# A change to a kernel

A Trainium2 kernel in raw Bass. Each change is traced through the code before it is run; then its result is given, and at the end why.

## The kernel

This version passes the check below. Parts that the changes do not touch are left out, as marked.

~~~python
from contextlib import ExitStack
import numpy as np
import concourse.bass as bass
from concourse import mybir
F32 = mybir.dt.float32
BF16 = mybir.dt.bfloat16
F16 = mybir.dt.float16
I32 = mybir.dt.int32
ALU = mybir.AluOpType
ACT = mybir.ActivationFunctionType
AX = mybir.AxisListType.X
ENG = mybir.EngineType
P = 128
D = 64
HEADS = 4
HD = D // HEADS
K = 5
SLOTS = 5
# ... lines 19 to 21 left out
CH = 7
SUBS = 5
EE_A, EE_B = 3, 2
AHEAD = 2
SUM_SLOTS = SLOTS - 1
BEHIND = 2
# ... lines 28 to 34 stand in the diff
EPS = 1e-5
def program(nc, x, edges, dst, W1l, b1, W1r, W2l, b2, W2r, Wq, bq, Wk, bk, We, be, Wv, bv, edge_attr, out):
    N = x.shape[0]
    E = dst.shape[0]
    NB = -(-N // P)
    FULL = N // P
    REST = N - FULL * P
    GE = P * K
    G = E // GE
    TURNS = G // SLOTS
    BIG = TURNS // SUBS
    RING = SUBS * SLOTS
    CHUNKS = NB // CH
    WIDE = TURNS // 15 * 15
    ZEROED = NB // (BIG - 1)
    GC = TURNS
    GS = G - GC
    SUM_RING = SUBS * SUM_SLOTS
# ... lines 53 to 63 left out
    with ExitStack() as ctx:
# ... lines 65 to 68 left out
        def sem(name):
            return ctx.enter_context(nc.semaphore(name))
        node_x1 = sb("node_x1", [P, NB, 2 * D + 1], F32)
        node_x = node_x1[:, :, 0:2 * D]
        node_h = sb("node_h", [P, NB, 2 * D], F32)
# ... lines 74 to 78 left out
        kv = sb("kv", [P, SLOTS, K, 2 * D], F32)
# ... lines 80 to 83 left out
        at = EE_A * 2 * PAIRS * D
# ... lines 85 to 96 left out
        kqe = attention_space[:, K * P // 2:].rearrange("p (k f) -> p k f", k=K)
        attrT = sb("attrT", [P, PAIRS, P], F32)
        score = sb("score", [P, K * HEADS], F32)
        clipped = sb("clipped", [P, K * HEADS], F32)
        message = sb("message", [P, SLOTS, K, D], F32)
        def as_hots(tile, first, count=K):
# ... lines 103 to 111 left out
        def spare(count, dt=F32):
            spare_at[0] += count
            assert spare_at[0] <= SLOTS * K * D
            part = late[:, spare_at[0] - count:spare_at[0]]
# ... lines 116 to 121 left out
        rows = spare(D + 1)
        at = EE_A * 2 * PAIRS * D + tiles_a * K * D + NB * ROWS
# ... lines 124 to 127 left out
        assert at + P <= NB * ROW // 2 and kv_at + (SUBS - 1) * P <= SLOTS * K * 2 * D and SUBS == K
        after_h = node_h[:].rearrange("p b f -> p (b f)")
        hot32 = after_h[:, 0:SLOTS * K * P].rearrange("p (u k n) -> p u k n", u=SLOTS, k=K)
        at = SLOTS * K * P
        hot32_x = after_h[:, at:at + K * P].rearrange("p (k n) -> p k n", k=K)
        at += K * P
        hotT_x = after_h[:, at:at + K * P // 2].bitcast(BF16).rearrange("p (k n) -> p k n", k=K)
        at += K * P // 2
        q_block_x = after_h[:, at:at + ROW // 2].bitcast(BF16)
        at += ROW // 2
        edge_ids = after_h[:, at:at + SLOTS * K * P].bitcast(I32).rearrange("p (u e) -> p u e", u=SLOTS)
        at += SLOTS * K * P
        hotT = after_h[:, at:at + SLOTS * K * P // 2].bitcast(BF16).rearrange("p (u k e) -> p u k e", u=SLOTS, k=K)
        at += SLOTS * K * P // 2
# ... lines 142 to 148 stand in the diff
        mid = between[:, CH * 4 * D:CH * 5 * D].rearrange("p (i f) -> p i f", i=CH)
        assert 2 * D == P and CH * 5 * D <= K * NB * W // 2
        total = sb("total", [P, 2, CH], F32)
        raw_queries = message[:].rearrange("p u k d -> p (u k d)")[:, 0:3 * CH * D].rearrange("p (a i f) -> p a i f", a=3, i=CH)
        assert 3 * CH <= SLOTS * K
# ... lines 154 to 161 left out
        assert 10 * D <= CH * 2 * D
# ... lines 163 to 180 left out
        at = 3 * (G + 1)
        irow = later[:, at:at + 4 * G].bitcast(I32).rearrange("p (m g) -> p m g", m=4)
        at += 4 * G
        before = later[:, at:at + G + 1].bitcast(I32)
# ... lines 185 to 195 left out
        table = sb("table", [1, G + QUERIES + 8], I32)
# ... lines 197 to 205 left out
        ps_query = (ps_q, ps_kv[:, 512:1024], ps_e, ps_kv[:, 0:512], ps_sum)
        ps_node = [bank[:, K * D:(K + 1) * D] for bank in ps_query]
        assert len(ps_query) == SLOTS and QUERIES + 1 < SLOTS
        ps_main = [bank[:, half * (D + 1):(half + 1) * (D + 1)] for bank in (ps_sum, ps_q) for half in range(2)]
        ps_extra = ps_hot32[:, 0:D]
# ... lines 211 to 213 left out
        at = 2 * (D + 1)
# ... lines 215 to 220 left out
        weight = ps_t[:, 0:K * HEADS]
        kq = ps_t[:, 64:64 + K * D].rearrange("p (k f) -> p k f", k=K)
# ... lines 223 to 225 left out
        assert sum(count for _, count, _ in kvq_parts) == CH
# ... lines 227 to 233 left out
        for c in range(-1, CHUNKS + 1):
            two_order += [("normed", c - 1, half) for half in range(2) if 0 <= c - 1]
            two_order += [("rows", c + 1, half) for half in range(2) if c + 1 < CHUNKS]
        def two_use(kind, c, half):
            at = two_order.index((kind, c, half))
# ... lines 239 to 244 stand in the diff
        wT = sem("wT")
        w_ready = sem("w_ready")
        setup = sem("setup")
        span_ready = sem("span_ready")
# ... lines 249 to 259 left out
        def hold(engine):
            engine.nop(nofuse=True)
        class Pass:
            def __init__(self, name):
# ... lines 264 to 266 left out
                self.step = sem(f"{name}_step")
                self.added = sem(f"{name}_added")
                if name != "att":
                    self.x_hot, self.x_summed, self.x_added = (sem(f"{name}_x_{n}") for n in ("hot", "summed", "added"))
                    self.pair_hot, self.counted, self.copied = (sem(f"{name}_{n}") for n in ("pair_hot", "counted", "copied"))
                    self.rows, self.row_hot, self.row_summed = (sem(f"{name}_{n}") for n in ("rows", "row_hot", "row_summed"))
                    self.o_got, self.o_hot, self.o_summed, self.o_added, self.o_step = (
                        sem(f"{name}_o_{n}") for n in ("got", "hot", "summed", "added", "step"))
# ... lines 275 to 281 stand in the diff
                    self.scored = sem("att_scored")
                    self.clipped = sem("att_clipped")
                    self.weight = sem("att_weight")
                    self.message = sem("att_message")
        class Stage:
            def __init__(self, name, layer=False, table=False, norm=False):
# ... lines 288 to 290 left out
                if table:
# ... lines 292 to 298 left out
        class Extra:
            def __init__(self):
                self.apart, self.hot_c = sem("x_apart"), sem("x_hot_c")
                self.query = sem("x_query")
                self.hot32, self.summed, self.added = sem("x_hot32"), sem("x_summed"), sem("x_added")
        sum_x, sum_h, att, extra = Pass("sx"), Pass("sh"), Pass("att"), Extra()
# ... lines 305 to 315 left out
        def counted_words(engine, turn, n):
            _, words = nc.values_load_multi_w_load_instructions(
                counted_table[0:1, bass.ds(turn + SUBS, n)],
                engines=[engine], min_val=0, max_val=2**31 - 1,
                skip_runtime_bounds_check_because="any word is one of the table's, which are not negative")
            return [((w >> 15) & 127, (w >> 8) & 127, (w >> 1) & 127, w & 1) for w in words]
        def sum_words(engine, turn, ahead, n):
            _, words = nc.values_load_multi_w_load_instructions(
                sum_table[0:1, bass.ds(turn * SUM_SLOTS + (BEHIND + 1 - ahead), n)],
                engines=[engine], min_val=0, max_val=2**31 - 1,
                skip_runtime_bounds_check_because="any word is one of the table's, which are not negative")
            return [(w & 65535, (w >> 16) & 127, w >> 23) for w in words]
        def group_words(engine, turn, ahead, n):
            _, words = nc.values_load_multi_w_load_instructions(
                table[0:1, bass.ds(turn * SLOTS + (QUERIES + 1 - ahead), n)],
# ... lines 331 to 336 stand in the diff
                tiles_at.setdefault(2 * s + (2 if k < 2 else 3), []).append((s, k))
        copied_at = {2 * s + 4: s for s in range(SUBS)}
        turned_at = {EE_A: (0, 1, 2), EE_B: (0, 2)}
        made_at = {EE_A: (1, 2, 3), EE_B: (2, 3)}
# ... lines 341 to 344 left out
        def block_at(b):
            return nc.s_assert_within(
                b, 0, NB - 1, skip_runtime_bounds_check_because="blocks come from destinations below N, by the table")
        def over_features(a):
            return a.rearrange("p (i o) -> p i o", o=1).to_broadcast([P, CH, D])
        @block.sync
        def _(sp):
# ... lines 352 to 361 left out
            for i, b in enumerate((b1, b2)):
                sp.dma_start(bias[:, i, :], b.rearrange("(o d) -> o d", o=1).to_broadcast([P, D])).then_inc(w_landed, 16)
            def store_rows(d, view, tile, parts):
                with sp.Fori(0, CHUNKS) as c:
                    sp.wait_ge(d.ready, c * parts + parts)
                    sp.dma_start(view[:, bass.ds(c * CH, CH), :], tile[:, bass.ds(c * CH, CH), :]).then_inc(d.stored, 16)
            def load_sources(part, ring, landed, slots, first_group):
                sp.wait_ge(ids_in, 16 * landed)
                first, end = PARTS[part]
                sp.dma_start(src_ids[:, first * slots:end * slots, :],
                             edges_v[:, bass.ds(ring * (SUBS * slots) + (first_group + first * slots), (end - first) * slots), 0:K]).then_inc(ids_in, 16)
            def load_destinations(first, count):
                sp.dma_start(dst_ids[:, bass.ds(first * K, count * K)].rearrange("p (g k) -> p g k", g=count),
                             edges_v[:, bass.ds(first, count), K:2 * K]).then_inc(dst_in, 16)
            def load_edges(ring):
                load_destinations(ring * SUM_RING + GC, SUM_RING)
                load_destinations(ring * SUBS, SUBS)
                sp.dma_start(counted_src[:, bass.ds(ring * (SUBS * K), SUBS * K)].rearrange("p (g k) -> p g k", g=SUBS),
                             edges_v[:, bass.ds(ring * SUBS, SUBS), 0:K]).then_inc(dst_in, 16)
            def load_attr(e, per):
                sp.dma_start(attr[:, 0:per, 0:K * D], attr_v[:, bass.ds(e, per), :]).then_inc(attr_in, 16)
            def feed_sums(p, phase, first_e, per):
# ... lines 384 to 396 left out
                with sp.Fori(0, BIG - 2) as T:
                    if not phase:
# ... lines 399 to 402 left out
                if not phase:
                    sp.wait_ge(dst_in, 16 * 3 * BIG)
                    sp.dma_start(dst_ids[:, G * K:].rearrange("p (g k) -> p g k", g=AHEAD), edges_v[:, 0:AHEAD, K:2 * K]).then_inc(dst_in, 16)
                for T in (BIG - 2, BIG - 1):
                    for j in range(SUBS):
                        refill(j, T, (T + 1) % BIG, T + 1, T * SUBS + j + 1 < TURNS, not (phase and T == BIG - 1))
                if phase:
                    for part in range(len(PARTS)):
# ... lines 411 to 449 stand in the diff
            sp.wait_ge(be_stored, 16)
            for i in range(2 * PAIRS):
                sp.dma_start(be_parts[0:SPLIT, i, :], be_dram).then_inc(be_landed, 16)
            load_sources(1, 0, 1, SUM_SLOTS, GC)
# ... lines 454 to 457 left out
            feed_sums(sum_h, 1, EE_A * TURNS, EE_B)
            store_rows(d_kvq, kv_rows_v, node_h, len(kvq_parts))
            feed_attention(att)
            with sp.Fori(0, CHUNKS - 1) as c:
                sp.wait_ge(d_end.normed, c + 1)
                sp.dma_start(out_full[:, bass.ds(c * CH, CH), :], node_x[:, bass.ds(c * CH, CH), D:2 * D]).then_inc(d_end.stored, 16)
            sp.wait_ge(d_end.normed, CHUNKS)
            sp.dma_start(out_full[:, (CHUNKS - 1) * CH:FULL, :], node_x[:, (CHUNKS - 1) * CH:FULL, D:2 * D]).then_inc(d_end.stored, 16)
            sp.dma_start(out[FULL * P:N, :], node_x[0:REST, FULL, D:2 * D]).then_inc(d_end.stored, 16)
            sp.wait_ge(d_end.stored, 16 * (CHUNKS + 1))
        @block.gpsimd
        def _(pool):
# ... lines 470 to 483 left out
            def gather(p, through, phase, table_rows, into, width):
# ... lines 485 to 488 left out
                def beyond_windows(T, j):
                    skipped, _, _, some = counted_words(ENG.Pool, T * SUBS + j, 1)[0]
                    with pool.If(some):
                        pool.wait_ge(p.number, T * NUMBERS + NUMBERS)
                        pool.wait_ge(p.o_added, skipped * NB + 1)
                        hold(pool)
                        for k in range(K):
                            row_gather(into[:, SLOTS, k, 0:width], ring_src[:, j * K + k:j * K + k + 1], p.o_got)
                def ring(T, first_slots_free, slots):
                    for j in range(SUBS):
                        for part, (first, _) in enumerate(PARTS):
                            if j == first:
                                pool.wait_ge(ids_in, T * (16 * len(PARTS)) + 16 * (phase * BIG * len(PARTS) + part + 1))
                        for u in range(slots):
# ... lines 503 to 509 stand in the diff
                                if first_slots_free and at == min(beyond_at):
                                    pool.wait_ge(table_ready, 1)
                                beyond_windows(T, beyond_at[at])
                            for k in range(K):
                                row_gather(into[:, at % SLOTS, k, 0:width], src_ids[:, at, k:k + 1], p.got[at % SLOTS])
                if phase == 2:
                    with pool.Fori(0, BIG) as T:
                        ring(T, False, SLOTS)
                elif phase:
# ... lines 519 to 524 left out
            def scale(c, d):
                pool.wait_ge(d.rooted, c + 1)
                z = node_x[:, c * CH:(c + 1) * CH, D:2 * D]
                nc.gpsimd.tensor_tensor(z, z, over_features(std[:, c * CH:(c + 1) * CH]), ALU.mult).then_inc(d.normed, 1)
# ... lines 529 to 553 left out
        def _(pe):
# ... lines 555 to 559 left out
            for i in range(3):
                last = nc.tensor.transpose(ps_t[0:D, 512 + i * D:512 + (i + 1) * D], w_in[:, 4 + i, :], ident[0:D, 0:D])
            last.then_inc(wT, 1)
# ... lines 563 to 583 left out
            def sum_pairs(p, phase, first_e, per, nodes, width, rows_there, there):
# ... lines 585 to 611 left out
                def sum_beyond(T, s):
                    skipped, _, _, some = counted_words(ENG.PE, T * SUBS + s, 1)[0]
# ... lines 614 to 622 left out
                with pe.Fori(0, BIG) as T:
                    for j in range(SUBS):
                        t = T * SUBS + j
                        words = sum_words(ENG.PE, t, 0, SUM_SLOTS)
                        for u in range(SUM_SLOTS):
                            at = j * SUM_SLOTS + u
                            before, first, more = words[u]
# ... lines 630 to 660 left out
            def layer_one(d):
                def turn(c):
                    pe.wait_ge(d.meant, c + 1)
                    for half, (first, end, bank) in enumerate(one_banks[c % 2]):
                        if c >= 2:
                            pe.wait_ge(d.copied, 2 * (c - 2) + half + 1)
                        turn_blocks(node_x, c, first, end, bank, d.turned)
# ... lines 668 to 680 left out
            def layer_two(d, kvq):
                def turn(kind, c):
                    if kind == "rows":
                        pe.wait_ge(d.meant, c + 1)
                    else:
                        pe.wait_ge(d.normed, c + 1)
                    for half, (first, end) in enumerate(HALVES):
                        at, bank = two_use(kind, c, half)
                        if at >= 3:
                            pe.wait_ge(d.copied, at - 2)
                        if kind == "rows":
                            turn_blocks(node_h, c, first, end, bank, d.turned)
                        else:
                            turn_blocks(node_x, c, first, end, bank[0:D], d.turned, slice(D, 2 * D))
                def multiply(c):
                    pe.wait_ge(d.copied, two_use("rows", c, 1)[0] + 1)
# ... lines 697 to 713 left out
                for c in range(CHUNKS):
                    multiply(c)
                    if c > 0:
                        turn("normed", c - 1)
                    if c + 1 < CHUNKS:
                        turn("rows", c + 1)
                    if c > 0:
                        keys_values_queries(c - 1)
                turn("normed", CHUNKS - 1)
                keys_values_queries(CHUNKS - 1)
            def query_rows(to, turned, block_rows):
                for k in range(K):
                    for s in range(SPLIT):
                        mm = nc.tensor.matmul(to[:, k * D:(k + 1) * D], turned[:, k, :], block_rows[:, s * D:(s + 1) * D],
# ... lines 728 to 738 stand in the diff
                nc.tensor.matmul(ps_query[u][:, 0:1], ones16[:], zeros16[:, 0:1], start=False, stop=True).then_inc(p.query, 1)
            def sum_messages(to, one_hots, messages):
                for k in range(K):
# ... lines 742 to 755 stand in the diff
                        pe.wait_ge(p.message, g + SLOTS)
# ... lines 757 to 765 stand in the diff
                with pe.Fori(0, TURNS - 1) as t:
                    turn(t, False)
# ... lines 768 to 774 stand in the diff
            layer_one(d_one)
            sum_pairs(sum_h, 1, EE_A * TURNS, EE_B, node_h, D, d_one.ready, CHUNKS)
            layer_two(d_two, d_kvq)
            attend(att, extra)
        @block.scalar
        def _(act):
# ... lines 781 to 785 left out
            nc.scalar.dma_start(node_x[:, 0:FULL, D:2 * D], x_full).then_inc(x_in, 16)
            nc.scalar.dma_start(node_x[0:REST, FULL, D:2 * D], x_rest).then_inc(x_in, 16)
# ... lines 788 to 795 left out
            def square(c, d, into):
                act.wait_ge(d.centred, c + 1)
                nc.scalar.activation(into, node_x[:, c * CH:(c + 1) * CH, D:2 * D], ACT.Square).then_inc(d.squared, 1)
# ... lines 799 to 801 left out
            def layer_two(d, kvq):
# ... lines 803 to 810 left out
                def keys_and_values(c):
                    act.wait_ge(kvq.product, c + 1)
                    for first, count, part in kvq_parts:
                        nc.scalar.copy(node_h[:, c * CH + first:c * CH + first + count, :],
                                       part[:, 0:count * 3 * D].rearrange("p (i f) -> p i f", i=count)[:, :, 0:2 * D]).then_inc(kvq.ready, 1)
# ... lines 816 to 828 left out
            def edge_tiles(p, first_e, per, parts_before):
                def copy_counts(T, s):
                    if s == 0:
                        act.wait_ge(p.rows, T + 1)
# ... lines 833 to 844 left out
                with act.Fori(0, BIG) as T:
                    for part, (first, end) in enumerate(PARTS):
# ... lines 847 to 862 left out
                        nc.scalar.dma_start(ee_v[:, bass.ds(T * (SUBS * per) + (first_e + first * per), (end - first) * per), :],
                                            ee_out[part][:, 0:(end - first) * per, :]).then_inc(ee_stored, 16)
            edge_tiles(sum_x, 0, EE_A, 0)
            layer_one(d_one)
            edge_tiles(sum_h, EE_A * TURNS, EE_B, BIG * len(PARTS))
# ... lines 868 to 870 left out
            p, x = att, extra
            def block_edges(apart, into, ids, b, done, count, ready):
                nc.scalar.activation(apart, ids, ACT.Square, bias=opposite[:, bass.ds(b, 1)]).then_inc(done, 1)
                act.wait_ge(done, count)
# ... lines 875 to 889 stand in the diff
                        hold(act)
# ... lines 891 to 910 stand in the diff
            nc.scalar.activation(unused[:], zero[:], ACT.Sqrt)
            for c in range(CHUNKS):
                square(c, d_end, squares[:, c * CH:(c + 1) * CH, :])
                if c > 0:
# ... lines 915 to 917 left out
        def _(dve):
            v = nc.vector
            class Steps:
                def __init__(self, s, base=0):
                    self.s, self.base, self.n = s, base, 0
                def link(self, ins):
                    ins.then_inc(self.s, 1)
# ... lines 925 to 936 stand in the diff
                for _ in range(FREE):
                    v.engine_nop().then_inc(p.summed, 1)
                for _ in range(K):
                    v.engine_nop().then_inc(p.counted, 1)
                for one in (p.copied, p.rows, p.o_added):
                    v.engine_nop().then_inc(one, 1)
            for _ in range(SLOTS - 1):
                v.engine_nop().then_inc(att.message, 1)
            v.memset(node_x[:, FULL, :], 0.0).then_inc(consts, 1)
            v.memset(node_x[:, 0:FULL, 0:D], 0.0)
            v.memset(degree[:], 0.0)
            v.memset(node_x1[:, :, 2 * D:], 1.0)
# ... lines 949 to 983 left out
            v.engine_nop().then_inc(w_ready, 1)
# ... lines 985 to 1023 left out
            def one_hot(g, b, into):
                return v.scalar_tensor_tensor(into, dst_ids[:, bass.ds(g * K, K)].rearrange("p (k o) -> p k o", o=1).to_broadcast([P, K, P]),
                                              base[:, bass.ds(b, 1)], columns.rearrange("p (o n) -> p o n", o=1).to_broadcast([P, K, P]),
                                              ALU.subtract, ALU.is_equal)
# ... lines 1028 to 1059 left out
            def beyond_window(p, T, s, nodes, count_edges):
                skipped, _, _, some = counted_words(ENG.DVE, T * SUBS + s, 1)[0]
# ... lines 1062 to 1087 left out
            def add_windows(p, T, which, last_add, nodes, count_edges):
                words = counted_words(ENG.DVE, T * SUBS - SUBS, SUBS)
# ... lines 1090 to 1098 left out
            def further(p, word, g, nodes, count_edges):
                before, first, more = word
# ... lines 1101 to 1113 left out
            def sum_ring(p, T, nodes, count_edges):
                ring_numbers(p, T)
                for j in range(SUBS):
                    t = T * SUBS + j
                    words = sum_words(ENG.DVE, t, BEHIND + 1, SUM_SLOTS + 2 * BEHIND + 1)
                    for u in range(SUM_SLOTS):
# ... lines 1120 to 1126 left out
                        if at % 2:
                            dve.wait_ge(p.hot, g + 1)
                            added = add_two(p, words[u:u + 2], at - 3, T * (SUM_RING // 2) + at // 2 + 1, nodes, count_edges)
# ... lines 1130 to 1137 left out
            def sum_pairs(p, nodes, count_edges, destinations_follow):
# ... lines 1139 to 1155 left out
                words = sum_words(ENG.DVE, TURNS, BEHIND + 1, BEHIND + 1)
# ... lines 1157 to 1161 left out
                added = add_two(p, words[1:], 2, GS // 2 + 1, nodes, count_edges)
# ... lines 1163 to 1167 left out
                for which in range(2):
                    add_windows(p, BIG, which, added, nodes, count_edges)
                    added = v.engine_nop()
            def mean(c, d, nodes):
                sums = nodes[:, c * CH:(c + 1) * CH, 0:D]
                v.tensor_tensor(sums, sums, over_features(degree[:, c * CH:(c + 1) * CH]), ALU.mult).then_inc(d.meant, 1)
            def centre(c, d):
# ... lines 1175 to 1177 left out
                v.scalar_tensor_tensor(z, over_features(total[:, c % 2]), -1.0 / D, z, ALU.mult, ALU.add).then_inc(d.centred, 1)
            def variance(c, d, squared):
                of = var[:, c * CH:(c + 1) * CH]
                dve.wait_ge(d.squared, c + 1)
                v.tensor_reduce(of, squared, AX, ALU.add).then_inc(d.spread, 1)
                dve.wait_ge(d.spread, c + 1)
                v.tensor_scalar(of, of, 1.0 / D, EPS, ALU.mult, ALU.add).then_inc(d.var, 1)
            def inverse_root(c, d):
                dve.wait_ge(d.std, c + 1)
                of = std[:, c * CH:(c + 1) * CH]
                v.reciprocal(of, of).then_inc(d.rooted, 1)
# ... lines 1189 to 1197 left out
            for c in range(CHUNKS):
                h = node_h[:, c * CH:(c + 1) * CH, D:2 * D]
                dve.wait_ge(d_one.product, c + 1)
                v.tensor_tensor(h, products_in(one_products[c % 2]), bias[:, 0:1, :].to_broadcast([P, CH, D]), ALU.add).then_inc(d_one.read, 1)
# ... lines 1202 to 1217 left out
            for c in range(CHUNKS):
                z = node_x[:, c * CH:(c + 1) * CH, D:2 * D]
                dve.wait_ge(d_two.product, c + 1)
                v.tensor_tensor(z, z, products_in(ps_q), ALU.add).then_inc(d_two.read, 1)
# ... lines 1222 to 1230 left out
            st.link(v.tensor_copy(columns, iota[:]))
            dve.wait_ge(split_done, CHUNKS)
            dve.wait_ge(d_kvq.stored, 16 * CHUNKS)
            hold(dve)
# ... lines 1235 to 1296 stand in the diff
                if c > 0:
                    variance(c - 1, d_end, squares[:, (c - 1) * CH:c * CH, :])
                if c > 1:
                    inverse_root(c - 2, d_end)
# ... lines 1301 to 1303 left out
def kernel(**inputs):
    import concourse.bacc as bacc
    from concourse.bass_utils import run_bass_kernel_spmd as run
    E = inputs["src"].shape[0]
    ids = [np.asarray(inputs[n]).reshape(E // (P * K), P, K) for n in ("src", "dst")]
    arrays = {"x": inputs["x"], "edges": np.concatenate(ids, axis=2), "dst": inputs["dst"]}
# ... lines 1310 to 1324 left out
~~~

## The check

Each version is built for the chip and then run in the instruction-level simulator with its race detector on. The run must end, and the outputs must be finite and agree with the reference within bounds. A version can fail by a data race, a semaphore race, a deadlock, NaN or inf, wrong values, a read of memory that it has not written, or a refusal by the build. The simulator fills memory that was never written with NaN and refuses most reads of bytes that still belong to an earlier tile. The race detector takes semaphore waits and drains, with what follows from them, as order. Queue order serves between TensorE's matmuls and transposes, except in the row-tile case below; on another engine it does not order a compute instruction's write after an earlier compute instruction's read, whatever the distance. It also counts as data races, when nothing orders them, two engines on one PSUM bank and 32-partition quadrant, reads included; two matmuls from different row tiles of one tiling mode into one bank and quadrant; and two Pool instructions in which different Q7 cores both read or both write the same 16 partitions, the cores being counted from each operand's start partition. A wait on an engine's compute instruction covers its earlier compute instructions. Most reads of SBUF or PSUM bytes last written under another tensor's name are refused, padding included.

## Change 1, to the kernel above

~~~diff
--- before.py
+++ after.py
@@ -28,7 +28,8 @@
 WINDOW_HOTS, WINDOWS_SUMMED = 1, (3, 7)
 FREE = SLOTS - 1
 QUERIES = 3
-QUERIED = 1
+QUERIED = 5
+PREPARED = 1
 W = 10
 NUMBERS = 4
 PARTS = ((0, 3), (3, 5))
@@ -142,7 +143,11 @@
         q_block = after_h[:, at:at + SLOTS * ROW // 2].bitcast(BF16).rearrange("p (u f) -> p u f", u=SLOTS)
         at += SLOTS * ROW // 2
         apart, apart_x = after_h[:, at:at + K * P], after_h[:, at + K * P:at + 2 * K * P]
-        assert at + 2 * K * P <= NB * 2 * D
+        at += 2 * K * P
+        LISTED = G + QUERIES + 8
+        block_list = after_h[0:1, at:at + LISTED].bitcast(I32)
+        row_list = after_h[0:1, at + LISTED:at + 2 * LISTED].bitcast(I32)
+        assert at + 2 * LISTED <= NB * 2 * D
         squares = after_h[:, NB * D:].rearrange("p (b f) -> p b f", b=NB)
         stage = between[:, 0:CH * 2 * D].rearrange("p (i f) -> p i f", i=CH)
         stageT = between[:, CH * 2 * D:CH * 4 * D].rearrange("p (i f) -> p i f", i=CH)
@@ -239,6 +244,7 @@
             first, end = HALVES[half]
             return at, two_banks[at % 3][:, 0:(end - first) * P]
         x_in = sem("x_in")
+        lists_ready = sem("lists_ready")
         w_landed = sem("w_landed")
         dst_landed = sem("dst_landed")
         consts = sem("consts")
@@ -275,7 +281,8 @@
                     self.number = sem(f"{name}_number")
                 else:
                     self.ee = [sem(f"att_ee{i}") for i in range(len(PARTS))]
-                    self.ids = [sem(f"att_ids{u}") for u in range(SLOTS)]
+                    self.ids = [sem(f"att_ids{i}") for i in range(len(PARTS))]
+                    self.keyed, self.reduced = sem("att_keyed"), sem("att_reduced")
                     self.apart = sem("att_apart")
                     self.hot_c = sem("att_hot_c")
                     self.query = sem("att_query")
@@ -331,6 +338,16 @@
                 engines=[engine], min_val=0, max_val=2**31 - 1,
                 skip_runtime_bounds_check_because="any word is one of the table's, which are not negative")
             return [(w & 65535, (w >> 16) & 127, w >> 23) for w in words]
+        def listed(engine, words, turn, ahead, n, least, most):
+            _, values = nc.values_load_multi_w_load_instructions(
+                words[0:1, bass.ds(turn * SLOTS + (QUERIES + 1 - ahead), n)],
+                engines=[engine], min_val=least, max_val=most,
+                skip_runtime_bounds_check_because="the lists hold blocks of nodes and the rows' places, by the table")
+            return values
+        def split_word(w):
+            return w & 65535, (w >> 16) & 127, w >> 23
+        def raw_words(engine, turn, ahead, n):
+            return listed(engine, table, turn, ahead, n, 0, 2**31 - 1)
         tiles_at = {}
         for s in range(SUBS):
             for k in range(K):
@@ -411,39 +428,40 @@
                         load_sources(part, 0, 2 * (2 * BIG) + part, SLOTS, 0)
             def feed_attention(p):
                 sp.wait_ge(d_kvq.stored, 16 * CHUNKS)
-                def load_ids(g, u):
-                    sp.dma_start(edge_ids[:, u, :], dst[bass.ds(g * GE, GE)].rearrange("(o e) -> o e", o=1).to_broadcast([P, GE])).then_inc(p.ids[u], 16)
-                def reload_ids(g, u):
-                    sp.wait_ge(p.hot_c, g + 2)
-                    load_ids(g + SLOTS, u)
+                def load_ids(t, part):
+                    first, end = PARTS[part]
+                    sp.dma_start(edge_ids[:, first:end, :].rearrange("p u e -> p (u e)"),
+                                 dst[bass.ds((t * SLOTS + first) * GE, (end - first) * GE)].rearrange("(o e) -> o e", o=1).to_broadcast([P, (end - first) * GE])
+                                 ).then_inc(p.ids[part], 16)
+                def reload_ids(t, part):
+                    sp.wait_ge(p.hot_c, t * SLOTS + (PARTS[part][1] - SLOTS + PREPARED))
+                    load_ids(t, part)
                 def products(t, part):
                     first, end = PARTS[part]
                     sp.wait_ge(p.message, t * SLOTS + end)
                     sp.dma_start(ee_in[:, first:end].rearrange("p u k f -> p u (k f)"),
                                  ee_v[:, bass.ds(t * SLOTS + first, end - first), :]).then_inc(p.ee[part], 16)
-                def turn(t, ids):
-                    for u in range(SLOTS):
-                        if u < ids:
-                            reload_ids(t * SLOTS + (u + QUERIES), (u + QUERIES) % SLOTS)
-                        for part, (_, end) in enumerate(PARTS):
-                            if u + 1 == end:
-                                products(t + 1, part)
-                for u in range(SLOTS):
-                    load_ids(u, u)
+                def turn(t, last):
+                    reload_ids(t + 1, 1)
+                    products(t + 1, 0)
+                    if not last:
+                        reload_ids(t + 2, 0)
+                    products(t + 1, 1)
+                for part in range(len(PARTS)):
+                    load_ids(0, part)
                 sp.wait_ge(ee_stored, 16 * 2 * BIG * len(PARTS) + 16)
                 for part in range(len(PARTS)):
                     products(0, part)
-                for g in range(QUERIES):
-                    reload_ids(g, g)
+                reload_ids(1, 0)
                 with sp.Fori(0, BIG - 1) as T:
                     for j in range(SUBS):
-                        turn(T * SUBS + j, SLOTS)
+                        turn(T * SUBS + j, False)
                         for part, (_, end) in enumerate(PARTS):
                             if j + 1 == end:
                                 load_sources(part, T + 1, 2 * (2 * BIG + T + 1) + part, SLOTS, 0)
                 with sp.Fori(TURNS - SUBS, TURNS - 2) as t:
-                    turn(t, SLOTS)
-                turn(TURNS - 2, SLOTS - QUERIES)
+                    turn(t, False)
+                turn(TURNS - 2, True)
             load_edges(0)
             sp.wait_ge(be_ready, 1)
             sp.dma_start(be_dram.rearrange("s d -> (s d)").rearrange("(o f) -> o f", o=1), be_split[:].rearrange("o s d -> o (s d)")).then_inc(be_stored, 16)
@@ -503,7 +521,8 @@
                             at = j * slots + u
                             if phase == 2 and at % 2 == 0:
                                 pool.wait_ge(p.query, T * RING + (at + QUERIED))
-                            if not (first_slots_free and at < SLOTS):
+                                hold(pool)
+                            if not (first_slots_free and at < SLOTS) and not (phase == 2 and at % 2 == 0):
                                 pool.wait_ge(through, T * (SUBS * slots) + at + 1)
                                 hold(pool)
                             if phase < 2 and at in beyond_at:
@@ -728,11 +747,11 @@
                                               start=False, stop=False)
                 return mm
             def queries(p, x, g, u, word):
-                pe.wait_ge(p.hot_c, g + 1)
+                pe.wait_ge(p.hot_c, g + (PREPARED + 1))
                 nc.tensor.matmul(ps_query[u][:, 0:K * D], ones16[:], zeros16[:], start=True, stop=False)
                 query_rows(ps_query[u], hotT[:, u], q_block[:, u])
-                before, first, more = word
-                with pe.If(more):
+                with pe.If(word):
+                    before, first, more = split_word(word)
                     with pe.Fori(0, more) as j:
                         pe.wait_ge(x.hot_c, before + j + 1)
                         query_rows(ps_query[u], hotT_x, q_block_x).then_inc(x.query, 1)
@@ -742,14 +761,14 @@
                     mm = nc.tensor.matmul(to, one_hots[:, k, :], messages[:, k, :], start=(k == 0), stop=(k == K - 1))
                 return mm
             def extra_sums(x, word, u):
-                before, first, more = word
-                with pe.If(more):
+                with pe.If(word):
+                    before, first, more = split_word(word)
                     with pe.Fori(0, more) as j:
                         pe.wait_ge(x.hot32, before + j + 1)
                         sum_messages(ps_extra, hot32_x, message[:, u]).then_inc(x.summed, 1)
             def attend(p, x):
                 def turn(t, last):
-                    words = group_words(ENG.PE, t, 1, SLOTS + QUERIES + 1)
+                    words = raw_words(ENG.PE, t, 1, SLOTS + QUERIES + 1)
                     for u in range(SLOTS):
                         g = t * SLOTS + u
                         of = (u - 1) % SLOTS
@@ -757,9 +776,10 @@
                         sum_messages(ps_node[(u + QUERIES) % SLOTS], hot32[:, of], message[:, of])
                         extra_sums(x, words[u], of)
                         if not (last and u + QUERIES >= SLOTS):
-                            pe.wait_ge(p.scored, g + 1)
+                            pe.wait_ge(p.scored, g + QUERIED)
                             queries(p, x, g + QUERIES, (u + QUERIES) % SLOTS, words[u + QUERIES + 1])
-                words = group_words(ENG.PE, 0, 0, QUERIES)
+                pe.wait_ge(lists_ready, 1)
+                words = raw_words(ENG.PE, 0, 0, QUERIES)
                 for g in range(QUERIES):
                     nc.tensor.matmul(ps_node[g], ones16[:], zeros16[:, 0:D], start=True, stop=True)
                     queries(p, x, g, g, words[g])
@@ -768,7 +788,7 @@
                 turn(TURNS - 1, True)
                 pe.wait_ge(p.message, G + SLOTS)
                 sum_messages(ps_node[QUERIES], hot32[:, SLOTS - 1], message[:, SLOTS - 1]).then_inc(p.summed, 1)
-                extra_sums(x, group_words(ENG.PE, TURNS, 1, 1)[0], SLOTS - 1)
+                extra_sums(x, raw_words(ENG.PE, TURNS, 1, 1)[0], SLOTS - 1)
             pe.wait_ge(table_ready, 1)
             pe.wait_ge(be_landed, 16 * 2 * PAIRS)
             sum_pairs(sum_x, 0, 0, EE_A, node_x1, D + 1, x_in, 32)
@@ -875,15 +895,16 @@
                 nc.scalar.activation(into, apart.rearrange("n (e k) -> n k e", k=K), ACT.Relu, bias=unit[:], scale=-1.0).then_inc(ready, 1)
             def block_queries(into, b):
                 nc.scalar.copy(into.rearrange("p (a f) -> p a f", a=1), node_q[:, bass.ds(b, 1), :])
-            def prepare(g, turn, u, word):
-                before, first, more = word
-                act.wait_ge(p.ids[u], turn * 16 + 16)
+            def prepare(g, turn, u, b, word):
+                for part, (first_u, _) in enumerate(PARTS):
+                    if u == first_u:
+                        act.wait_ge(p.ids[part], turn * 16 + 16)
                 hold(act)
-                block_queries(q_block[:, u], block_at(first))
-                if not (isinstance(g, int) and g == 0):
-                    act.wait_ge(p.hot_c, g)
-                block_edges(apart, hotT[:, u], edge_ids[:, u], block_at(first), p.apart, g + 1, p.hot_c)
-                with act.If(more):
+                block_queries(q_block[:, u], block_at(b))
+                act.wait_ge(p.hot_c, g + PREPARED)
+                block_edges(apart, hotT[:, u], edge_ids[:, u], block_at(b), p.apart, g + (PREPARED + 1), p.hot_c)
+                with act.If(word):
+                    before, first, more = split_word(word)
                     with act.Fori(0, more) as j:
                         n = before + j
                         act.wait_ge(x.query, n + 1)
@@ -891,20 +912,23 @@
                         block_queries(q_block_x, block_at(first + j + 1))
                         block_edges(apart_x, hotT_x, edge_ids[:, u], block_at(first + j + 1), x.apart, n + 1, x.hot_c)
             def weights(t, last):
-                words = group_words(ENG.Activation, t, -(QUERIES + 1), SLOTS)
+                blocks = listed(ENG.Activation, block_list, t, -(QUERIES + 1), SLOTS, 0, NB - 1)
+                words = raw_words(ENG.Activation, t, -(QUERIES + 1), SLOTS)
                 for u in range(SLOTS):
                     g = t * SLOTS + u
-                    act.wait_ge(p.clipped, g + 1)
+                    act.wait_ge(p.clipped, g + QUERIED + 1)
                     nc.scalar.activation(weight, clipped[:], ACT.Exp).then_inc(p.weight, 1)
                     ahead = u + QUERIES + 1
                     if not (last and ahead >= SLOTS):
                         act.wait_ge(p.query, g + QUERIED + 1)
-                        prepare(g + (QUERIES + 1), t + ahead // SLOTS, ahead % SLOTS, words[u])
+                        prepare(g + (QUERIES + 1), t + ahead // SLOTS, ahead % SLOTS, blocks[u], words[u])
             act.wait_ge(d_kvq.stored, 16 * CHUNKS)
             nc.scalar.activation(unused[:], var[:, 0:1], ACT.Exp)
-            words = group_words(ENG.Activation, 0, 0, QUERIES + 1)
+            act.wait_ge(lists_ready, 1)
+            blocks = listed(ENG.Activation, block_list, 0, 0, QUERIES + 1, 0, NB - 1)
+            words = raw_words(ENG.Activation, 0, 0, QUERIES + 1)
             for g in range(QUERIES + 1):
-                prepare(g, 0, g, words[g])
+                prepare(g, 0, g, blocks[g], words[g])
             with act.Fori(0, TURNS - 1) as t:
                 weights(t, False)
             weights(TURNS - 1, True)
@@ -925,12 +949,15 @@
                     self.n += 1
                     dve.wait_ge(self.s, self.base + self.n)
             st = Steps(setup)
-            v.engine_nop().then_inc(att.scored, 1)
             v.engine_nop().then_inc(ee_stored, 16)
             for s in (ee_copied, ee_made, sum_x.x_added, sum_h.x_added):
                 v.engine_nop().then_inc(s, 1)
-            for _ in range(QUERIED):
-                v.engine_nop().then_inc(att.query, 1)
+            for s in (att.query, att.scored, att.keyed, att.reduced, att.clipped, att.weight):
+                for _ in range(QUERIED):
+                    v.engine_nop().then_inc(s, 1)
+            for s in (att.apart, att.hot_c):
+                for _ in range(PREPARED):
+                    v.engine_nop().then_inc(s, 1)
             v.engine_nop().then_inc(extra.added, 1)
             v.engine_nop().then_inc(extra.query, 1)
             for p in (sum_x, sum_h):
@@ -1235,62 +1262,73 @@
             v.memset(message[:, SLOTS - 1], 0.0)
             v.memset(hot32[:, SLOTS - 1], 0.0).then_inc(att.message, 1)
             p, x = att, extra
-            def score_edges(s, u, g):
-                s.link(v.tensor_tensor(kq, kv[:, u, :, 0:D], ps_query[u][:, 0:K * D].rearrange("p (k f) -> p k f", k=K), ALU.mult))
+            v.tensor_single_scalar(block_list, table[:], 16, ALU.logical_shift_right)
+            st.link(v.tensor_single_scalar(row_list, table[:], 1 << 23, ALU.is_ge))
+            st.link(v.tensor_single_scalar(block_list, block_list, 127, ALU.bitwise_and))
+            st.link(v.tensor_single_scalar(row_list, row_list, -1, ALU.mult))
+            st.link(v.tensor_tensor(table[:], table[:], row_list, ALU.bitwise_and))
+            v.tensor_scalar(row_list, block_list, 2 * D + 1, D, ALU.mult, ALU.add).then_inc(lists_ready, 1)
+            dve.wait_ge(lists_ready, 1)
+            def score_edges(u, g):
+                v.tensor_tensor(kq, kv[:, u, :, 0:D], ps_query[u][:, 0:K * D].rearrange("p (k f) -> p k f", k=K), ALU.mult).then_inc(p.keyed, 1)
+                dve.wait_ge(p.keyed, g + QUERIED + 1)
                 v.tensor_tensor(kqe, ee_in[:, u], kq, ALU.mult).then_inc(p.scored, 1)
-                dve.wait_ge(p.scored, g + 2)
-                s.link(v.tensor_reduce(score[:], kqe.rearrange("p k (h f) -> p (k h) f", h=HEADS), AX, ALU.add))
+                dve.wait_ge(p.scored, g + QUERIED + 1)
+                v.tensor_reduce(score[:], kqe.rearrange("p k (h f) -> p (k h) f", h=HEADS), AX, ALU.add).then_inc(p.reduced, 1)
+                dve.wait_ge(p.reduced, g + QUERIED + 1)
                 v.tensor_scalar(clipped[:], score[:], -5.0, 5.0, ALU.max, ALU.min).then_inc(p.clipped, 1)
             def weigh(u, g):
-                dve.wait_ge(p.weight, g + 1)
+                dve.wait_ge(p.weight, g + QUERIED + 1)
                 v.tensor_tensor(
                     message[:, u].rearrange("p k (h f) -> p k h f", h=HEADS),
                     kv[:, u, :, D:2 * D].rearrange("p k (h f) -> p k h f", h=HEADS),
                     weight.rearrange("p (k h o) -> p k h o", k=K, o=1).to_broadcast([P, K, HEADS, HD]), ALU.mult).then_inc(p.message, 1)
-            def add_sums(b, sums):
-                nodes = node_x[:, bass.ds(block_at(b), 1), D:2 * D]
-                return v.tensor_tensor(nodes, nodes, sums.rearrange("p (o f) -> p o f", o=1), ALU.add)
+            node_rows = node_x1[:].rearrange("p b f -> p (b f)")
+            def add_sums(row, sums):
+                nodes = node_rows[:, bass.ds(nc.s_assert_within(
+                    row, D, (NB - 1) * (2 * D + 1) + D, skip_runtime_bounds_check_because="rows come from blocks below NB, by the table"), D)]
+                return v.tensor_tensor(nodes, nodes, sums, ALU.add)
             def extra_sums(word, g):
-                before, first, more = word
-                with dve.If(more):
+                with dve.If(word):
+                    before, first, more = split_word(word)
                     with dve.Fori(0, more) as j:
                         n = before + j
                         b = block_at(first + j + 1)
                         one_hot(nc.s_assert_within(g, 0, G - 1, skip_runtime_bounds_check_because="the table's first words are 0"), b, hot32_x).then_inc(x.hot32, 1)
-                        dve.wait_ge(x.added, n + 1)
                         dve.wait_ge(x.summed, n + 1)
-                        add_sums(b, ps_extra).then_inc(x.added, 1)
+                        add_sums(b * (2 * D + 1) + D, ps_extra).then_inc(x.added, 1)
+                        dve.wait_ge(x.added, n + 2)
+                        hold(dve)
             def score_turn(t, last):
-                words = group_words(ENG.DVE, t, QUERIES + 1, QUERIES + 1 + SLOTS + 1)
+                blocks = listed(ENG.DVE, block_list, t, -1, SLOTS, 0, NB - 1)
+                rows_of = listed(ENG.DVE, row_list, t, QUERIES + 1, SLOTS, 0, NB * (2 * D + 1))
+                words = raw_words(ENG.DVE, t, 1, SLOTS)
                 for u in range(SLOTS):
                     g = t * SLOTS + u
-                    s = Steps(p.step, g * 2)
                     dve.wait_ge(p.got[u], t * (16 * K) + 16 * K)
                     hold(dve)
                     for part, (first, _) in enumerate(PARTS):
                         if u == first:
                             dve.wait_ge(p.ee[part], t * 16 + 16)
                     dve.wait_ge(p.query, g + QUERIED + 1)
-                    score_edges(s, u, g)
+                    score_edges(u, g)
                     if not (last and u + 1 == SLOTS):
-                        one_hot(g + 1, block_at(words[u + QUERIES + 2][1]), hot32[:, (u + 1) % SLOTS])
-                    dve.wait_ge(x.added, words[u + QUERIES][0] + 1)
-                    add_sums(words[u][1], ps_node[u])
+                        one_hot(g + 1, block_at(blocks[u]), hot32[:, (u + 1) % SLOTS])
+                    add_sums(rows_of[u], ps_node[u])
                     weigh(u, g)
-                    extra_sums(words[u + QUERIES], g - 1)
-            one_hot(0, block_at(group_words(ENG.DVE, 0, 0, 1)[0][1]), hot32[:, 0])
+                    extra_sums(words[u], g - 1)
+            one_hot(0, block_at(listed(ENG.DVE, block_list, 0, 0, 1, 0, NB - 1)[0]), hot32[:, 0])
             with dve.Fori(0, TURNS - 1) as t:
                 score_turn(t, False)
             score_turn(TURNS - 1, True)
-            words = group_words(ENG.DVE, TURNS, QUERIES + 1, QUERIES + 2)
+            rows_of = listed(ENG.DVE, row_list, TURNS, QUERIES + 1, QUERIES + 1, 0, NB * (2 * D + 1))
+            words = raw_words(ENG.DVE, TURNS, 1, 1)
             dve.wait_ge(p.message, G + SLOTS)
-            dve.wait_ge(x.added, words[QUERIES][0] + 1)
             dve.wait_ge(p.summed, 1)
             for i in range(QUERIES + 1):
-                add_sums(words[i][1], ps_node[i]).then_inc(p.added, 1)
+                add_sums(rows_of[i], ps_node[i]).then_inc(p.added, 1)
                 dve.wait_ge(p.added, i + 1)
-            extra_sums(words[QUERIES], G - 1)
-            dve.wait_ge(x.added, words[QUERIES + 1][0] + 1)
+            extra_sums(words[0], G - 1)
             hold(dve)
             for c in range(CHUNKS):
                 centre(c, d_end)
~~~

### Trace

1. Hunks, in order.
- Constants: `QUERIED` goes 1→5 and `PREPARED = 1` is new.
- `after_h`: two int32 rows, `block_list` and `row_list`, sit behind `apart_x`, with a new assert.
- Semaphores: `lists_ready`, `keyed` and `reduced` are new; `ids` goes from five semaphores to two, one per part.
- Helpers: `listed`, `split_word` and `raw_words` are new.
- SP: the `edge_ids` reload goes from per group to per part, slots 0..2 and 3..4.
- Pool: even positions drop the `through` wait.
- PE: waits are shifted, and words are split inside `If(word)`.
- ACT: `prepare` takes a block and a word, and its counts are shifted.
- DVE: preloads grow, the lists are built, per-group waits change, `add_sums` takes a row, and the `x.added` waits move.

2. Does the list arithmetic work? A word is before (16 bits), first (7), more (9). `block_list` = table >> 16, then & 127, which is `first`. `row_list` = table >= 2^23, true exactly when more ≥ 1; below 2^24 the fp32 comparison is exact, and above it rounding cannot cross 2^23. Times -1 gives all ones or 0, and the AND keeps the word or makes it 0. The first shift has no link of its own, but the wait after `is_ge` covers it before `block_list` is masked. `row_list` is then block*129+64, whose maximum (NB-1)*129+64 is the asserted one. `dve.wait_ge(lists_ready, 1)` and the same waits on PE and ACT stand before the loads.

3. Do the list indices match? Group g is at g+4.
- DVE rows: ahead 4 starts at 5t, so `rows_of[u]` is group g-4. PE puts group g-1's sum in `ps_node[(u+3)%5]`, so group g-4 is in `ps_node[u]`. They agree.
- DVE `blocks`: ahead -1 starts at 5t+5, which is g+1, as `one_hot(g + 1, ...)` needs. `words` with ahead 1 is g-1.
- ACT: the start is 5t+8, so g+4; the last end is G+8, inside G+11.
- Tail: start G gives groups G-4..G-1 in banks 0..3, and `raw_words(TURNS,1,1)` is group G-1.

4. Can the lists collide with `squares`? They share `after_h`, but ACT squares only after `d.centred`, and DVE reaches `centre` after its last list read and `hold(dve)`. ACT's own list loads come earlier in its stream. N and E are not printed, so the space total cannot be formed; growth is 2*(G+11) words.

5. Shifted counts. `scored` starts at 5 and holds g+6 after group g. PE waits for g+5, meaning group g-1 is scored, as 1 and g+1 meant before. `keyed`, `reduced`, `clipped` and `weight` also start at 5 and are awaited at g+6. `apart` and `hot_c` start at 1; `prepare(g)` leaves `hot_c` at g+2, its preceding wait g+1 is prepare(g-1), and PE waits for g+2. All consistent.

6. Is Pool's dropped wait implied? At an even position it waits `p.query` ≥ g+5, which is queries(g-1). PE issues that in its step g-4, behind `pe.wait_ge(p.message, g + SLOTS)`, there g+1, so weigh(g-5) is done. That frees kv slot g%5. Odd positions keep their wait. Closed for g≥5; earlier slots have no prior message.

7. Are read-modify-writes of `node_x` ordered without the `x.added` waits? Between two ordinary `add_sums`, DVE waits on `keyed` of the next group, raised by a later DVE instruction, so the earlier add is covered. An extra add follows `x.summed`, which PE raises after `x.hot32`, raised by DVE after the ordinary add. Afterwards `dve.wait_ge(x.added, n + 2)` matches the preload of 1. Tail adds wait one by one. Closed.

8. Does SP reload `edge_ids` only after its last reader? `reload_ids(t, part)` waits for `hot_c` ≥ 5t + end - 5 + 1. Let L be the last group overwritten, 5(t-1)+end-1; the threshold is L+2.
- `reload_ids(1, 0)`: L=2, waits for 4.
- `reload_ids(1, 1)` in turn 0: L=4, waits for 6.
- Middle, t=10, part 0: L=47, waits for 49.
- Last, `reload_ids(TURNS-1, 1)`: L=5(TURNS-1)-1, waits for L+2.

By step 5, L+2 is reached when the main `block_edges` of prepare(L) finishes, raising `p.hot_c`.

9. Is that the last read of slot L%5? No. After the raise, the same `prepare` runs `act.If(word)`, and in it `block_edges(apart_x, hotT_x, edge_ids[:, u], block_at(first + j + 1), x.apart, ...)`, whose Square reads `edge_ids[:, u]` once per further block. The old code waited for `hot_c` ≥ g+2 with no preload, thus for prepare(g+1), which ACT issues after g's extras. With the preload of 1, the matching threshold would be L+3; the new one sits one below. Slots 0, 1 and 3 are safe because a later group in the part is awaited; slots 2 and 4 are not.

10. Does anything else on SP order it? `reload_ids(t+1, 1)` follows `products(t, 1)`, which waits for message 5t+5, i.e. weigh(5t-1). Group L=5t+4 is prepared in ACT's step 5t, only after score(5t), so that wait says nothing about its extras. `reload_ids(t+2, 0)` follows message 5t+8, i.e. weigh(5t+2), while L=5t+7 is prepared in step 5t+3. SP waits on none of `x.apart`, `x.hot_c` or `x.query`. The DMA write to `edge_ids[:, 0:3]` or `[:, 3:5]` is unordered with ACT's extra Square.

11. Do extras occur in slots 2 or 4? `more` counts a group's blocks beyond the first. A group holds 640 edges and a block 128 nodes. The space baseline needs at least some 80 blocks, so tens of boundaries are crossed within groups or at their edges, and two of five slots are exposed. With unsorted destinations still more groups would be. The exact distribution is not printed, but an affected group is close to certain.

12. Weighing. The fault met first is the `edge_ids` reload against ACT's extra reads at the end of each part. The threshold lets it happen whatever the speed, and the race detector needs only the missing order. Wrong values would need the DMA to win, so they rank lower. Everything else traced closes. The forecast is a data race in SBUF.

Verdict before the run: it fails with a data race (chance of passing: 5 in 100).

### Result

The version failed with a data race.

~~~text
RaceCondition: Single-core race (core 0)
WRITE(node_h) without proper synchronization with prior op READ(node_h) which is Activation instruction #2385, but this WRITE is only synchronized with Activation instructions through #2383. The current op is SDMA packets on HWDGE queue of SP (qSPDynamicHW) engines 0,1,2,3,4,5,6,7,8,9,10,11,12,13,14,15 (#559 on engine 0).
Prior Instruction I-9032 : ACT Activation out=[dt.float32@node_h_set+10176:[[12544, 128], [1, 640]]] in=[dt.int32@node_h_set+6816:[[12544, 128], [1, 640]], dt.float32@opposite_set:R[Activation_tmp_9030][[98, 128], [1, 1]], 1, 0] func=ActivationFunctionType.Square  update:S[x_apart]++1
Current Instruction I-559 :  SP DMACopy out=[dt.int32@node_h_set+6176:[[12544, 128], [1, 1280]], R64[SP_bcreg0_lo:SP_bcreg0_hi]] in=[dt.int32@in_dst_set:R[SP_tmp_557][[0, 128], [1, 1280]], R64[SP_bcreg0_lo:SP_bcreg0_hi]] queue=qSPDynamicHW mode=Copy oob_is_err=True cce_op=AluOpType.bypass single_packet=False ant_dge_precooked=True  update:S[att_ids1]+=16
~~~

## Trying a fix

Step 9 found this fault. The WRITE is #559, the part-1 reload through `att_ids1`, over 1280 words from 6176. The READ is Activation #2385, an extra Square raising `x_apart`, over slot 4's 640 words from 6816. SP is synchronized only through #2383. The wait needs one more prepared group.

~~~diff
--- before.py
+++ after.py
@@ -435,5 +435,5 @@
                                  ).then_inc(p.ids[part], 16)
                 def reload_ids(t, part):
-                    sp.wait_ge(p.hot_c, t * SLOTS + (PARTS[part][1] - SLOTS + PREPARED))
+                    sp.wait_ge(p.hot_c, t * SLOTS + (PARTS[part][1] - SLOTS + PREPARED + 1))
                     load_ids(t, part)
                 def products(t, part):
~~~

The count L+3 comes from `prepare(L+1)`, which ACT issues after every extra Square of group L, so both parts' reloads are ordered. The new risk is a deadlock: `prepare(L+1)` needs the other part's ids, but SP has already issued that load each time. The first wait becomes 5, met by the prologue's `prepare(3)`; the last needs group 5(TURNS-1), which exists. A second fault hidden until now remains the main doubt. Chance of passing: 86 in 100.

The patched version passed the check.

The run confirms that L+3 orders both reloads after their readers and that no deadlock follows in the simulator; the patched version was not run on a chip. It cures the fault and keeps the merged loads. A reload no longer overlaps the main block of group L+1, as it did not with the per-group load. The printed code shows no other wait to mend. The lists, the shifted counts and Pool's dropped wait passed together, so none is proven alone.

## Why change 1 failed

The rule, from the check's text: a wait on an engine's compute instruction covers its earlier compute instructions, not later ones. Before the change, `reload_ids` waited for `g + 2` and `hot_c` had no preload, so it waited on `prepare(g+1)`, behind all extras of g.

A chip could be harmed. The Trainium skill's page "Trainium Architecture — The Big Picture" says engines synchronize only through semaphores, and an extra read may first stall on `x.query` while the DMA lands new ids. No run shown here produced wrong values.

The trace in hindsight. Steps 8 and 9 decided the case, and both hold: the thresholds 4, 6 and 49 for L = 2, 4 and 47 are L+2 each time, while the extra reads come after that raise. Step 10's search also holds: the preceding message waits cover only weigh(5t-1) and weigh(5t+2).

Step 11 rested on an estimate that groups with further blocks fall in slots 2 or 4. The message settles it for slot 4; for slot 2 it shows nothing. The patched version differs by one line, and its pass agrees in the simulator with what the other steps concluded of lists, shifted counts, Pool's dropped wait and the `x.added` waits. No second fault showed.

To carry over. When per-slot reloads are merged or a semaphore gains a preload, recompute the threshold against the last reader of the last slot, including reads inside a conditional that follow the increment being awaited.
